# A change to a kernel

A Trainium2 kernel in raw Bass. Each change is traced through the code before it is run; then its result is given, and at the end why.

## The inputs

From the reference program:

~~~python
kernel_name = 'mk_adj_resnorm_d4_adj_256_a24c0c'
~~~

The reference program's inputs, by name, type and shape:

~~~text
x: float32 [4096, 256]
adj: int32 [4096, 4096]
L0_gnn_W: float32 [4, 256, 64]
L0_gnn_a: float32 [4, 128, 1]
L1_gnn_W: float32 [256, 256]
L1_gnn_a1: float32 [64]
L1_gnn_a2: float32 [64]
L2_gnn_W: float32 [256, 256]
L2_gnn_a_src: float32 [256, 1]
L2_gnn_a_dst: float32 [256, 1]
L2_gnn_W_bcdt: float32 [256, 384]
L2_gnn_b_bcdt: float32 [384]
L2_gnn_abp_w: float32 [128, 256]
L2_gnn_abp_b: float32 [256]
L2_gnn_cp_w: float32 [128, 1]
L2_gnn_cp_b: float32 [1]
L2_gnn_W_hz: float32 [256, 1024]
L2_gnn_b_hz: float32 [1024]
L2_gnn_out_w: float32 [512, 256]
L2_gnn_out_b: float32 [256]
L2_gnn_fe1_w: float32 [256, 512]
L2_gnn_fe1_b: float32 [512]
L2_gnn_fe_ln_g: float32 [512]
L2_gnn_fe_ln_b: float32 [512]
L2_gnn_fe2_w: float32 [512, 256]
L2_gnn_fe2_b: float32 [256]
L2_gnn_A: float32 [128]
L2_gnn_D: float32 [1]
L2_gnn_g1_w: float32 [512, 512]
L2_gnn_g1_b: float32 [512]
L2_gnn_g_ln_g: float32 [512]
L2_gnn_g_ln_b: float32 [512]
L2_gnn_g2_w: float32 [512, 256]
L2_gnn_g2_b: float32 [256]
L2_gnn_ln_g: float32 [256]
L2_gnn_ln_b: float32 [256]
L3_gnn_W: float32 [256, 256]
L3_gnn_b: float32 [256]
L3_gnn_a: float32 [256, 1]
~~~

## The kernel

This version passes the check below. Parts that the changes do not touch are left out, as marked.

~~~python
from contextlib import ExitStack
import concourse.bass as bass
from concourse import mybir
ds = bass.ds
ALU = mybir.AluOpType
ACT = mybir.ActivationFunctionType
AX = mybir.AxisListType
RMAX = bass.bass_isa.ReduceOp.max
F32 = mybir.dt.float32
BF16 = mybir.dt.bfloat16
FP8 = mybir.dt.float8e4
U8 = mybir.dt.uint8
U32 = mybir.dt.uint32
I32 = mybir.dt.int32
P = 128
N = 4096
F = 256
T = N // P
QT = 4
QUADS = T // QT
H = 4
D = F // H
C = D + 1
PARTS = 3
KW = PARTS * C
GT = 4
GI = GT * P
NG = N // GI
BITS = 8
Q = T // BITS
WORDS = GI // 4
ONE = 0x40404040
BIG = 2.0 ** 60
SLOPES = (0.01, 0.2, 0.2)
# ... lines 35 to 41 stand in the diff
DI = 512
SD = 128
ET = 2
EI = ET * P
# ... lines 46 to 53 stand in the diff
    def enter(self, i, per):
        self.base, self.per, self.local = self.start + i * per, per, 0
    def settle(self):
        self.start += self.local
        self.base, self.local = self.start, 0
# ... lines 59 to 62 left out
    def next(self):
        self.local += 1
        return self.base + self.local
def gnn_kernel(nc, A, out, last_layer=3):
    with ExitStack() as ctx:
        def sb(name, shape, dt=F32):
            return ctx.enter_context(nc.sbuf_tensor(name, shape, dt))
        def sem(name):
            return ctx.enter_context(nc.semaphore(name))
        packed = sb("packed", [P, Q, N // 4], U32)
# ... lines 73 to 78 left out
        edge = rings[:, 0:2 * Q * WORDS].rearrange("p (s q w) -> p s q w", s=2, q=Q)
        pos = ring[:, 0]
        neg = ring[:, 1]
        srow = sb("srow", [P, 2, GI])
        arena = sb("arena", [P, T * F])
        weights = sb("weights", [P, 2, F + 2 * H])
        avec = sb("avec", [P, 2, F])
        bvec = sb("bvec", [P, F])
        scores = sb("scores", [P, 2 * H, T])
        kscores = sb("kscores", [P, H, T])
        kpass = sb("kpass", [P, 2, T])
        emul = sb("emul", [P, 2, H, T])
        cmul = sb("cmul", [P, 2, H, T])
        zrow = sb("zrow", [P, 3, H, T])
        smax = sb("smax", [P, 2, H])
# ... lines 94 to 101 left out
        minus_half, minus_one = exponents[:, 0:1], exponents[:, 1:1 + GT].unsqueeze(2)
        credits = sb("credits", [P, 16])
        ident = sb("ident", [P, P])
# ... lines 105 to 116 stand in the diff
        xT = xT.rearrange("p (t k n) -> p t k n", t=QT, k=2)
        proom = vtmp_pool[:, :, :, :].rearrange("p a n c -> p (a n c)")
        class Room:
            def __init__(self, view):
                self.view, self.at = view, 0
            def take(self, *shape):
                n = 1
                for d in shape:
                    n *= d
                piece = self.view[:, self.at:self.at + n]
                self.at += n
                assert self.at <= self.view.shape[1]
                names = "abc"[:len(shape)]
# ... lines 130 to 142 stand in the diff
        row = {name: room.take(w) for name, w in row_widths.items()}
        hatt, hs2, henh, gate, fused = (room.take(ET, F) for _ in range(5))
        whs = room.take(ET, F)
        room = Room(rroom)
        whT, hsT, uT = room.take(2, EI), room.take(2, EI), room.take(4, EI)
        bcdt, baT = room.take(ET, 3 * SD), room.take(EI)
        room = Room(aroom)
        z_tanh, h_part = room.take(2, EI), room.take(2, EI)
        room = Room(sroom)
        z_part, dt_exp = room.take(2, EI), room.take(ET, SD)
        room = Room(proom)
        ba, c_prod, est, base = room.take(ET, SD), room.take(SD), room.take(3, ET, 16), room.take(ET, F)
        wide_g = Room(sums[:, :, :, :, :].rearrange("p a t k c -> p (a t k c)")).take(ET, DI)
# ... lines 156 to 161 stand in the diff
        attn_dram = nc.dram_tensor("attn_dram", [N, F], F32)[:, :]
        bank = [ctx.enter_context(nc.psum_tensor(f"bank{i}", [P, 512], F32)) for i in range(8)]
        src_dram = [nc.dram_tensor(f"src_dram{l}", [H * T, P], F32)[:, :] for l in range(3)]
# ... lines 165 to 169 left out
        s_packmm = sem("pack_matmul")
        s_packed = sem("packed_stored")
        s_const = sem("constants_made")
        s_dve = sem("dve_chain")
# ... lines 174 to 180 left out
        s_xtps = sem("xt_in_psum")
        s_xt = sem("xt_made")
        s_hps = sem("h_in_psum")
        s_h = sem("h_made")
# ... lines 185 to 189 left out
        s_pmax = sem("partition_max")
        s_max = sem("max_made")
        s_shift = sem("shifts_made")
        s_exps = sem("exps_made")
        s_emul = sem("layer3_weights_made")
        s_vfirst = sem("dve_values_made")
        s_vals = sem("values_made")
        s_srow = [sem("srow_loaded0"), sem("srow_loaded1")]
        s_above = sem("above_made")
        s_sides = sem("sides_made")
        s_unit = sem("unit_multiplied")
        s_sums = sem("sums_made")
# ... lines 202 to 210 stand in the diff
        E.baT_ps, E.baT, E.ab_ps, E.hsT = (sem(n) for n in ("e_baT_in_psum", "e_baT_made", "e_abT_in_psum",
                                                            "e_hsT_made"))
        E.hz_ps, E.z_tanh, E.uT = (sem(n) for n in ("e_hz_in_psum", "e_z_tanh", "e_uT_made"))
        E.out_ps, E.hs2, E.parts = sem("e_out_in_psum"), sem("e_hs2_made"), sem("e_parts_made")
# ... lines 215 to 218 left out
        E.wide_ps, E.var, E.rstd, E.norm = (sem(n) for n in ("e_wide_in_psum", "e_wide_var", "e_wide_rstd",
                                                             "e_wide_normed"))
        E.lin, E.tanh, E.silu = (sem(n) for n in ("e_wide_scaled", "e_wide_tanh", "e_wide_silu"))
        E.T_ps, E.T = sem("e_wideT_in_psum"), sem("e_wideT_made")
        E.fe2_ps, E.henh, E.g2_ps, E.gate_in, E.gate = (sem(n) for n in (
            "e_fe2_in_psum", "e_henh_made", "e_g2_in_psum", "e_gate_in", "e_gate_tanh"))
        E.fused, E.fvar, E.frstd, E.fnorm, E.x = (sem(n) for n in (
            "e_fused", "e_fused_var", "e_fused_rstd", "e_fused_normed", "e_x_made"))
        block = ctx.enter_context(nc.Block())
        SUMS = NG * H + 1
        @block.sync
        def _(sp):
# ... lines 231 to 259 left out
            def score_rows(l):
                sp.wait_ge(s_src, l + 1)
                sp.dma_start(src_dram[l], srcT[:, :]).then_inc(s_srcst, 16)
                sp.wait_ge(s_srcst, 16 * (l + 1))
                flat = src_dram[l].rearrange("a b -> (a b)")
                def load(slot, grp):
                    sp.dma_start(srow[:, slot, :], flat[ds(grp * GI, GI)].partition_broadcast(P))\
                        .then_inc(s_srow[slot], 16)
# ... lines 268 to 273 stand in the diff
                    load(1, 1)
                    with sp.Fori(0, PACKING // 2) as gg:
                        for slot in range(2):
                            for i in range(GT):
                                load_adj(gg * (2 * GT) + (PACKED_FIRST + slot * GT + i))
                            load_next(gg + 1, slot)
                    first = 1 + PACKING // 2
# ... lines 281 to 310 stand in the diff
                    sp.dma_start(r, src.partition_broadcast(P)).then_inc(E.rows, 16)
# ... lines 312 to 317 stand in the diff
                    sp.wait_ge(E.parts, g)
                    load_attention(g)
            sp.dma_start(x[:, :, :], A["x"].rearrange("(t p) f -> p t f", p=P)).then_inc(s_x, 16)
            load_weights(0)
            for half in range(2):
                sp.dma_start(adj_in[:, half, :], A["adj"][0:P, half * 2048:(half + 1) * 2048])\
                    .then_inc(s_adj[half], 16)
            with sp.Fori(1, PACKED_FIRST) as t:
# ... lines 326 to 337 stand in the diff
                sp.wait_ge(s_xmade, q * QT + (T * (last_layer + 1) + QT))
                sp.dma_start(out[ds(q * (QT * P), QT * P), :].rearrange("(t p) f -> p t f", p=P),
                             x[:, ds(q * QT, QT), :]).then_inc(s_out, 16)
            sp.wait_ge(s_out, 16 * QUADS)
        loaded_weights = [16 * 10, 16 * 19, 16 * 22, 16 * 25]
        def value_parts(eng, chain, vtmp, kind, j0, n, p, slot):
# ... lines 344 to 354 left out
            eng.tensor_tensor(rest, big, part[0], ALU.subtract).then_inc(chain.sem, 1)
# ... lines 356 to 360 left out
            return eng.tensor_tensor(part[2], rest, part[1], ALU.subtract)
        VALUE_LINKS = 4
        @block.gpsimd
# ... lines 364 to 371 stand in the diff
                               base=0, pattern=[[-1, P]], channel_multiplier=1).then_inc(s_pool, 1)
            pool.wait_ge(s_pool, chain.next())
# ... lines 374 to 392 left out
            def stage_x():
                pool.wait_ge(s_x, 16)
                with pool.Fori(0, QUADS) as q:
                    pool.wait_ge(s_xtps, q * 2 + 1)
# ... lines 397 to 403 stand in the diff
                if l < 3:
                    pool.wait_ge(s_exps, l + 1)
                else:
                    pool.wait_ge(s_emul, 1)
                with pool.Fori(0, POOL_CHUNKS[l]) as c:
                    chain.enter(c, VALUE_LINKS)
# ... lines 410 to 419 stand in the diff
                    pool.tensor_tensor(quot[:, 0], sums[:, par, :, 0, :], c[0], ALU.mult)
                    pool.tensor_tensor(quot[:, 1], sums[:, par, :, 1, :], c[1], ALU.mult)\
# ... lines 422 to 424 left out
                    pool.tensor_tensor(quot[:, 2], quot[:, 0], quot[:, 1], ALU.add).then_inc(s_pool, 1)
# ... lines 426 to 444 left out
                done.then_inc(s_quot, 1)
            def attention(l):
                kinds = 2 if l < 3 else 1
                per_group = VALUE_LINKS * kinds + (3 if l < 3 else 2)
# ... lines 449 to 455 stand in the diff
                            chain.enter(g, links)
                            if p < H - 1:
                                for kind in range(kinds):
                                    made = value_parts(pool, chain, vtmp_pool, kind, g * GT, GT, p + 1, 1 - p % 2)
                                made.then_inc(s_vals, 1)
                            quotient(l, p, g, par)
                    chain.leave(NG)
                if l < 3:
                    return
                quotient(3, H - 1, 0, 0)
                quotient(3, H - 1, 1, 1)
                make_rstd(4, 0)
                chain.settle()
                with pool.Fori(1, NG // 2) as gg:
                    chain.enter(gg - 1, 2 * (2 + 1))
                    for par in range(2):
                        quotient(3, H - 1, gg * 2 + par, par)
                        make_rstd(4, gg * 2 + (par - 1))
                chain.leave(NG // 2 - 1)
                make_rstd(4, QUADS - 1)
                chain.settle()
            def rstd(stats, waits, at, signal):
                pool.wait_ge(waits, at)
                pool.nop(nofuse=True)
                pool.tensor_scalar(stats[:, 8:9], stats[:, 7:8], EPS, None, ALU.add).then_inc(s_pool, 1)
                pool.wait_ge(s_pool, chain.next())
# ... lines 482 to 488 stand in the diff
                        pool.wait_ge(E.norm, at + (t + 1))
                        pool.tensor_tensor(tiles[:, t, :], tiles[:, t, :], row[gain], ALU.mult).then_inc(s_pool, 1)
                        pool.wait_ge(s_pool, chain.next())
                        pool.tensor_tensor(tiles[:, t, :], tiles[:, t, :], row[shift], ALU.add).then_inc(E.lin, 1)
# ... lines 493 to 534 left out
            for l in range(last_layer + 1):
                if l == 3:
                    dense2()
                if l > 0:
                    rstd_of_quads(l)
# ... lines 540 to 547 stand in the diff
                rstd_of_quads(last_layer + 1)
        @block.scalar
        def _(act):
            def dense(l, q):
                for half in range(2):
                    act.wait_ge(s_xtps, q * 2 + (l * 2 * QUADS + half + 2))
                    act.activation(xT[:, 2 * half:2 * half + 2].rearrange("p t k n -> p (t k n)"), bank[half][:, :],
                                   ACT.Copy).then_inc(s_xt, 1)
# ... lines 556 to 571 left out
            def elu_exp(q):
                act.wait_ge(s_elumin, q + 1)
                act.activation(ex, low, ACT.Exp).then_inc(s_eluexp, 1)
            def stats(l):
                if l < 3:
                    act.wait_ge(s_srcps, l + 1)
# ... lines 578 to 584 stand in the diff
                else:
                    act.activation(emul[:, 0, 0, :], emul[:, 0, 0, :], ACT.Exp).then_inc(s_exps, 1)
            def attention(l):
                with act.Fori(0, H // 2) as pp:
                    for slot in range(2):
                        p = pp * 2 + slot
                        act.activation(kpass[:, slot:slot + 1, :], kscores[:, ds(p, 1), :], ACT.Copy)\
                            .then_inc(s_kpass, 1)
                        act.wait_ge(s_kpass, p + (l * H + 1))
                        act.nop(nofuse=True)
                        with act.Fori(0, NG // 2) as gg:
                            for par in range(2):
                                act.wait_ge(s_srow[par], (p * (NG // 2) + gg + (l * H * NG // 2 + 1)) * 16)
                                act.nop(nofuse=True)
                                for k in range(BITS):
                                    act.wait_ge(s_sides, (p * NG + gg * 2) * BITS
                                                + (l * H * UNITS + par * BITS + k - 1 + CREDIT))
                                    act.nop(nofuse=True)
                                    for q in range(Q):
                                        last = act.activation(
# ... lines 605 to 610 stand in the diff
                    for t in range(ET):
                        act.wait_ge(E.T_ps, at + (t + 1))
                        act.activation(wideT[:, t].rearrange("p k n -> p (k n)"), bank[(7, 5)[t]][:, :],
                                       ACT.Copy, scale=scale).then_inc(E.T, 1)
                def tanhs(at, out_tiles, tiles):
                    for t in range(ET):
                        act.wait_ge(E.lin, at + (t + 1))
                        act.activation(out_tiles[t], tiles[:, t, :], ACT.Tanh, scale=0.5).then_inc(E.tanh, 1)
# ... lines 619 to 666 left out
            for l in range(last_layer + 1):
# ... lines 668 to 680 left out
                    tanh_rows(QUADS - 1)
                else:
# ... lines 683 to 690 stand in the diff
                with act.Fori(0, QUADS) as q:
                    elu_exp(q)
        @block.tensor
        def _(pe):
            def dense(l, q):
                for half in range(2):
                    for i in (2 * half, 2 * half + 1):
                        pe.wait_ge(s_xmade, q * QT + (l * T + i + 1))
# ... lines 699 to 710 left out
            def pack(t):
                for half in range(2):
# ... lines 713 to 721 left out
                    last.then_inc(s_packmm, 1)
            def src_rows(l):
                pe.wait_ge(s_h, T * (l + 1) + 1)
                pe.transpose(bank[4][:, 0:P], scores[:, 0:H, :].rearrange("p h t -> p (h t)"), ident[:, :])\
# ... lines 726 to 732 stand in the diff
                        first, final = (k == 0 and q == 0), (k == BITS - 1 and q == Q - 1)
                        for it in range(GT):
                            acc = bank[GT * par + it]
                            rows = slice(it * P, (it + 1) * P)
# ... lines 737 to 744 left out
                    last.then_inc(s_unit, 1)
                    if packing is not None and k % 2 == 0:
                        pack(packing + k // 2)
            def one_pass(l, slot, p):
                pe.wait_ge(s_vals, p * NG + (values_before(l) + POOL_CHUNKS[l]))
# ... lines 750 to 760 stand in the diff
                            one_pass(l, slot, pp * 2 + slot)
                    return
                pe.wait_ge(s_vals, POOL_CHUNKS[0])
                for begin, end in ((0, PACKING), (PACKING, NG)):
                    with pe.Fori(begin, end) as g:
                        pe.wait_ge(s_sums, g + 2)
                        pe.nop(nofuse=True)
                        group(0, 0, 0, g, g * GT + PACKED_FIRST if begin == 0 else None)
# ... lines 769 to 774 stand in the diff
                    for k in range(len(lhsT)):
                        last = pe.matmul(dst, lhsT[k], rhs[k], start=(k == 0), stop=(k == len(lhsT) - 1))
                    return last
                def rows(m, t):
# ... lines 779 to 790 left out
                def step(i, new, old):
# ... lines 792 to 851 left out
                    if new:
# ... lines 853 to 859 left out
                        for t in range(ET):
                            pe.wait_ge(E.T, T_count(i, 2) + (t + 1))
# ... lines 862 to 864 left out
                with pe.Fori(1, EG) as i:
                    step(i, True, True)
# ... lines 867 to 873 stand in the diff
                    dense2()
                pe.wait_ge(s_wfix, l + 1)
                with pe.Fori(0, QUADS) as q:
                    dense(l, q)
                    if l == 0:
# ... lines 879 to 885 stand in the diff
        def _(dve):
            chain = Chain(s_dve)
            def fold_weights(l):
                dve.wait_ge(s_w, loaded_weights[l])
                for k in range(2):
                    for s in range(2):
                        if l < 3:
                            product = prod[:, s, :]
                            dve.tensor_tensor(product, weights[:, k, 0:F], avec[:, s, :], ALU.mult).then_inc(s_dve, 1)
                            dve.wait_ge(s_dve, chain.next())
                            col = F + s * H
                            if l < 2:
                                dve.tensor_reduce(weights[:, k, col:col + H],
                                                  product.rearrange("p (h d) -> p h d", h=H), AX.X, ALU.add)\
# ... lines 900 to 909 stand in the diff
                for half in range(2):
                    dve.wait_ge(s_adj[half], (t + 1) * 16)
                    dve.wait_ge(s_packmm, t * 2 + (half + 1))
                    dve.tensor_scalar(adj_bf[:, half, :], adj_in[:, half, :], 0, None, ALU.is_gt)\
                        .then_inc(s_adjbf, 1)
            def store_packed(t):
                for half in range(2):
                    dve.wait_ge(s_packmm, t * 2 + (half + 1 + CREDIT))
# ... lines 918 to 992 left out
            def tanh_in(q):
                dve.wait_ge(s_h, q * QT + (3 * T + 1 + QT))
                dve.tensor_tensor(low, h[:, ds(q * QT, QT), :], bvec[:, :].unsqueeze(1).to_broadcast([P, QT, F]),
                                  ALU.add).then_inc(s_tanhin, 1)
            def tanh_scores(q):
                dve.wait_ge(s_tanh, q + 1)
                dve.tensor_tensor(low, ex, avec[:, 0:1, :].to_broadcast([P, QT, F]), ALU.mult).then_inc(s_dve, 1)
                dve.wait_ge(s_dve, chain.next())
                dve.tensor_reduce(scores[:, H, ds(q * QT, QT)], low, AX.X, ALU.add).then_inc(s_dve, 1)
                dve.wait_ge(s_dve, chain.next())
            def rest_of_first_values(l):
                with dve.Fori(POOL_CHUNKS[l], FIRST_CHUNKS) as c:
# ... lines 1005 to 1011 stand in the diff
                    dve.wait_ge(s_h, T * (l + 1) + 1)
                src, dst = scores[:, 0:H, :], scores[:, H:H + n, :]
                dve.tensor_reduce(smax[:, 0, 0:n], dst, AX.X, ALU.max).then_inc(s_pmax, 1)
                dve.wait_ge(s_max, l + 1)
                top = smax[:, 1, 0:n].unsqueeze(2).to_broadcast([P, n, T])
                shifted = dve.tensor_tensor(emul[:, 0, 0:n, :], dst, top, ALU.subtract)
                if l == 3:
                    shifted.then_inc(s_shift, 1)
                    dve.tensor_scalar(zrow[:, 0, 0, :], scores[:, 0, :], 0.0, None, ALU.not_equal).then_inc(s_dve, 1)
# ... lines 1021 to 1040 left out
                dve.tensor_scalar(kscores[:, :, :], dst, BIG, None, ALU.mult).then_inc(s_shift, 1)
                chain.settle()
                dve.wait_ge(s_exps, l + 1)
                with dve.Fori(0, FIRST_CHUNKS) as c:
                    chain.enter(c, VALUE_LINKS + 1)
                    value_parts(dve, chain, vtmp_dve, 1, c * CHUNK, CHUNK, 0, 0).then_inc(s_dve, 1)
                    dve.wait_ge(s_dve, chain.next())
                chain.leave(FIRST_CHUNKS)
# ... lines 1049 to 1065 stand in the diff
                    dve.nop(nofuse=True)
                    for i in range(QT):
                        last = dve.bn_stats(lnst[:, i, 0:6], x[:, ds(q * QT + i, 1), :].squeeze(1))
# ... lines 1069 to 1081 left out
            def group(l, g, gg, par, banks_before, packing=None, norm=None):
                if norm is None:
                    chain.enter(g, LINKS[l])
# ... lines 1085 to 1091 stand in the diff
                    if l == 3:
                        dve.wait_ge(s_unit, unit - 1 + CREDIT)
                        dve.tensor_scalar(edge[:, r], words, shift[0], ONE, shift[1], ALU.bitwise_and)\
                            .then_inc(s_sides, 1)
                    else:
# ... lines 1097 to 1099 left out
                        dve.wait_ge(s_above, unit + 1)
# ... lines 1101 to 1117 left out
            def attention(l):
                if l == 0:
                    for begin, end in ((0, PACKING // 2), (PACKING // 2, NG // 2)):
                        with dve.Fori(begin, end) as gg:
                            for par in range(2):
                                group(0, gg * 2 + par, gg, par, 0,
                                      gg * (2 * GT) + (PACKED_FIRST + par * GT) if begin == 0 else None)
                    evacuate(0, 0, 1, NG)
                    group(0, NG, 0, 0, None)
                    group(0, NG + 1, 0, 1, 0)
                    one_pass(0, 1, 1)
                    with dve.Fori(2, H) as p:
                        one_pass(0, p)
                elif l < 3:
                    with dve.Fori(0, H) as p:
                        one_pass(l, p)
                else:
                    with dve.Fori(0, H - 1) as p:
                        one_pass(l, p)
                    last_pass = (H - 1) * NG
                    for par in range(2):
                        group(3, last_pass + par, 0, par, 1 - par)
                    with dve.Fori(1, NG // 2) as gg:
                        for par in range(2):
                            group(3, gg * 2 + (last_pass + par), gg, par, 1 - par, norm=gg * 2 + (par - 2))
                    chain.leave(NG - 2)
                    evacuate(3, 1, 1, H * NG)
                    for q in (QUADS - 2, QUADS - 1):
                        for k in range(BITS):
                            output_norm(q, k)
                    chain.settle()
                    return
                if LINKS[l]:
# ... lines 1151 to 1156 stand in the diff
                dve.wait_ge(s_dve, chain.next())
                dve.tensor_scalar(ecol[:, 24:25], c_cp, 1.0, None, ALU.add).then_inc(s_dve, 1)
                dve.wait_ge(s_dve, chain.next())
                dve.tensor_scalar(c_d_twice, c_d, 2.0, None, ALU.mult)
                dve.tensor_scalar(c_hz_half, c_hz[:, 4:8], 0.5, None, ALU.mult).then_inc(E.ready, 1)
# ... lines 1162 to 1164 left out
                def stats(tile, st, signal):
                    n = tile.shape[-1]
                    dve.bn_stats(st[:, 0:6], tile).then_inc(s_dve, 1)
                    dve.wait_ge(s_dve, chain.next())
                    dve.nop(nofuse=True)
                    dve.bn_aggr(st[:, 6:8], st[:, 0:6]).then_inc(signal, 1)
# ... lines 1171 to 1286 left out
            dve.memset(credits[:, 2:3], 0.0).then_inc(s_sums, 1)
            for l in range(last_layer + 1):
                if l == 3:
                    dense2()
                fold_weights(l)
                if l == 0:
# ... lines 1293 to 1305 stand in the diff
    import numpy as _np
# ... lines 1307 to 1320 left out
~~~

## The check

Each version is built for the chip and then run in the instruction-level simulator with its race detector on. The run must end, and the outputs must be finite and agree with the reference within bounds. A version can fail by a data race, a semaphore race, a deadlock, NaN or inf, wrong values, a read of memory that it has not written, or a refusal by the build. The simulator fills memory that was never written with NaN and refuses most reads of bytes that still belong to an earlier tile. The race detector takes semaphore waits and drains, with what follows from them, as order. Queue order serves between TensorE's matmuls and transposes, except in the row-tile case below; on another engine it does not order a compute instruction's write after an earlier compute instruction's read, whatever the distance. It also counts as data races, when nothing orders them, two engines on one PSUM bank and 32-partition quadrant, reads included; two matmuls from different row tiles of one tiling mode into one bank and quadrant; and two Pool instructions in which different Q7 cores both read or both write the same 16 partitions, the cores being counted from each operand's start partition. A wait on an engine's compute instruction covers its earlier compute instructions. Most reads of SBUF or PSUM bytes last written under another tensor's name are refused, padding included.

## Change 1, to the kernel above

~~~diff
--- before.py
+++ after.py
@@ -35,7 +35,7 @@
 EPS = 1e-5
 CHUNK = 8
 FIRST_CHUNKS = T // CHUNK
-POOL_CHUNKS = {0: 3, 1: 3, 2: 3, 3: 1}
+POOL_CHUNKS = {0: 3, 1: 3, 3: 1}
 UNITS = NG * BITS
 PACKED_FIRST = QUADS
 PACKING = (T - PACKED_FIRST) // GT
@@ -46,8 +46,15 @@
 EG = T // ET
 CREDIT = 2
 NORM_LINKS = {1: 4, 2: 2, 3: 1, 4: 2}
+TURN = {0: 0, 1: 1, 3: 2}
 def values_before(l):
-    return sum(POOL_CHUNKS[m] + (H - 1) * NG for m in range(l))
+    return sum(POOL_CHUNKS[m] + (H - 1) * NG for m in TURN if m < l)
+def first_values_until(l):
+    return sum(FIRST_CHUNKS - POOL_CHUNKS[m] for m in TURN if m <= l)
+B2 = 1.0 - SLOPES[2]
+UP, DOWN = 2.0 ** 80, 2.0 ** -80
+ROW_CAP, COL_CAP = 90.0, 70.0
+VW = F + 1
 class Chain:
     def __init__(self, sem):
         self.sem, self.start, self.local, self.base = sem, 0, 0, 0
@@ -105,12 +112,14 @@
         powers = sb("powers", [P, BITS, P], BF16)
         adj_in = arena[:, 0:4096].bitcast(I32).rearrange("p (s n) -> p s n", s=2)
         adj_bf = arena[:, 4096:6144].bitcast(BF16).rearrange("p (s n) -> p s n", s=2)
-        attn2 = arena[:, :].rearrange("p (t f) -> p t f", f=F)
         packed_bytes = packed[:, :, :].bitcast(U8)
         vroom = values[:, :, :, :].rearrange("p s t c -> p (s t c)").bitcast(F32)
         rroom = rings[:, :].bitcast(F32)
         aroom = above[:, :, :, :].rearrange("p s q n -> p (s q n)").bitcast(F32)
         sroom = srow[:, :, :].rearrange("p s n -> p (s n)")
+        attn_out = rroom[:, CHUNK * 2 * C:CHUNK * 2 * C + 2 * GT * F].rearrange("p (o t f) -> p o t f", o=2, t=GT)
+        v2 = vroom[:, 0:T * VW].rearrange("p (q k c) -> p q k c", q=Q, k=BITS)
+        w2 = vroom[:, T * VW:T * VW + 2 * Q * GI].rearrange("p (r q n) -> p r q n", r=2, q=Q)
         tiles_room = vroom[:, T * KW:]
         low, ex, xs, xT = (tiles_room[:, i * QT * F:(i + 1) * QT * F] for i in range(4))
         low, ex, xs = (m.rearrange("p (t f) -> p t f", t=QT) for m in (low, ex, xs))
@@ -130,13 +139,14 @@
                 if len(shape) == 1:
                     return piece
                 return piece.rearrange(f"p ({' '.join(names)}) -> p {' '.join(names)}", **dict(zip(names, shape)))
-        room = Room(vroom)
+        room = Room(arena[:, :])
         m_fe1, m_fe2 = room.take(2, DI), room.take(4, F)
         m_bcdt, m_abp = room.take(2, 3 * SD), room.take(F)
         m_hz, m_out = room.take(2, 2 * DI), room.take(4, F)
-        m_g1, m_g2 = room.take(4, DI), room.take(4, F)
+        m_g1 = room.take(4, DI)
+        room = Room(vroom)
+        m_g2 = room.take(4, F)
         wide, wide_tanh, wideT = room.take(ET, DI), room.take(ET, DI), room.take(ET, 4, P)
-        room = Room(arena[:, :])
         row_widths = {"b_bcdt": 3 * SD, "cp_w": SD, "out_b": F, "fe1_b": DI, "fe_ln_g": DI, "fe_ln_b": DI,
                       "fe2_b": F, "g1_b": DI, "g_ln_g": DI, "g_ln_b": DI, "g2_b": F, "ln_g": F, "ln_b": F,
                       "A": SD}
@@ -156,6 +166,8 @@
         wide_g_tanh = [powers[:, :, :].bitcast(F32).rearrange("p k n -> p (k n)")[:, 0:DI],
                        quot[:, :, :, :].rearrange("p a t c -> p (a t c)")[:, 0:DI]]
         ecol = sb("ecol", [P, 32])
+        inv2 = sb("inv2", [P, 2, GT])
+        f2, q2 = cmul[:, 0, 0, :], cmul[:, 1, 0, :]
         c_abp, c_hz, c_hz_half = ecol[:, 0:2], ecol[:, 2:10], ecol[:, 10:14]
         c_d, c_cp, top_dt, sum_dt, inv_dt, one_c = (ecol[:, i:i + 1] for i in (14, 15, 16, 18, 20, 22))
         c_d_twice = ecol[:, 28:29]
@@ -202,9 +214,16 @@
         s_quot = sem("quotients_made")
         s_out = sem("out_stored")
         s_kpass = sem("pass_scores_made")
+        s2_row = sem("l2_row_shifted")
+        s2_rowexp = sem("l2_row_exp")
+        s2_w = sem("l2_weights_made")
+        s2_unit = sem("l2_unit_multiplied")
+        s2_inv = sem("l2_sums_inverted")
+        s2_out = sem("l2_quotients_made")
+        s2_stored = sem("l2_rows_stored")
         class E:
             pass
-        E.weights, E.rows, E.stored = sem("e_weights_loaded"), sem("e_rows_loaded"), sem("e_attention_stored")
+        E.weights, E.rows = sem("e_weights_loaded"), sem("e_rows_loaded")
         E.hatt, E.whs, E.ready = sem("e_attention_loaded"), sem("e_wh_staged"), sem("e_constants_ready")
         E.whT_ps, E.whT = sem("e_whT_in_psum"), sem("e_whT_made")
         E.bc_ps, E.top, E.exp, E.ba = (sem(n) for n in ("e_bcdt_in_psum", "e_dt_max", "e_dt_exp", "e_ba_made"))
@@ -268,6 +287,10 @@
                 def load_next(gg, slot):
                     sp.wait_ge(s_above, (gg * 2 + (l * H * NG + slot - 1)) * BITS)
                     load(slot, gg * 2 + slot)
+                if l == 2:
+                    load(0, 0)
+                    load(1, 1)
+                    return load
                 first = 0
                 if l == 0:
                     load(0, 0)
@@ -281,30 +304,28 @@
                 with sp.Fori(first, H * NG // 2) as gg:
                     for slot in range(2):
                         load_next(gg, slot)
-            def dense2():
-                def store(begin, end):
-                    sp.dma_start(attn_dram[:, begin:end].rearrange("(t p) f -> p t f", p=P),
-                                 attn2[:, :, begin:end]).then_inc(E.stored, 16)
+            def dense2(load_row):
                 def load(*matrices):
                     for name, m in matrices:
                         sp.dma_start(m, A[f"L2_gnn_{name}"].rearrange("(k p) f -> p k f", p=P))\
                             .then_inc(E.weights, 16)
-                sp.wait_ge(s_quot, 3 * H * NG - NG + CREDIT)
-                store(0, F - D)
-                sp.wait_ge(s_vals, values_before(3))
-                sp.wait_ge(s_unit, (3 * H - 1) * UNITS + CREDIT)
-                load(("W_bcdt", m_bcdt), ("fe1_w", m_fe1), ("W_hz", m_hz), ("fe2_w", m_fe2), ("out_w", m_out))
-                sp.wait_ge(s_quot, 3 * H * NG + CREDIT)
-                store(F - D, F)
-                sp.wait_ge(s_unit, 3 * H * UNITS + CREDIT)
-                load(("g1_w", m_g1), ("g2_w", m_g2))
+                load(("W_bcdt", m_bcdt), ("fe1_w", m_fe1), ("W_hz", m_hz), ("fe2_w", m_fe2), ("out_w", m_out),
+                     ("g1_w", m_g1))
                 sp.dma_start(m_abp, A["L2_gnn_abp_w"]).then_inc(E.weights, 16)
+                for g in range(NG):
+                    if g + 2 < NG:
+                        sp.wait_ge(s2_w, (g + 1) * BITS)
+                        load_row(g % 2, g + 2)
+                    sp.wait_ge(s2_out, g + 1 + CREDIT)
+                    sp.dma_start(attn_dram[g * GI:(g + 1) * GI, :].rearrange("(t p) f -> p t f", p=P),
+                                 attn_out[:, g % 2]).then_inc(s2_stored, 16)
+                sp.wait_ge(s2_unit, UNITS + CREDIT)
+                load(("g2_w", m_g2))
                 for name, c in (("abp_b", c_abp), ("b_hz", c_hz)):
                     sp.dma_start(c, A[f"L2_gnn_{name}"].rearrange("(c p) -> p c", p=P),
                                  allow_slow_non_contiguous=True).then_inc(E.rows, 16)
                 for name, c in (("D", c_d), ("cp_b", c_cp)):
                     sp.dma_start(c, A[f"L2_gnn_{name}"].partition_broadcast(P)).then_inc(E.rows, 16)
-                sp.wait_ge(E.stored, 32)
                 for name, r in row.items():
                     src = A[f"L2_gnn_{name}"]
                     src = src[:, 0] if name == "cp_w" else src
@@ -312,6 +333,7 @@
                 def load_attention(g):
                     sp.dma_start(hatt, attn_dram[ds(g * EI, EI), :].rearrange("(t p) f -> p t f", p=P))\
                         .then_inc(E.hatt, 16)
+                sp.wait_ge(s2_stored, 16 * NG)
                 load_attention(0)
                 with sp.Fori(1, EG) as g:
                     sp.wait_ge(E.T_ps, g * (3 * ET) - 2 * ET + ET)
@@ -326,12 +348,12 @@
                 load_adj(t)
             for l in range(4):
                 if l < 3:
-                    score_rows(l)
+                    load_row = score_rows(l)
                 if l < min(3, last_layer):
                     sp.wait_ge(s_h, T * (l + 1) + 1)
                     load_weights(l + 1)
                 if l == 2:
-                    dense2()
+                    dense2(load_row)
                 if l == last_layer:
                     break
             with sp.Fori(0, QUADS) as q:
@@ -364,8 +386,8 @@
         def _(pool):
             chain = Chain(s_pool)
             pool.memset(exponents[:, 1:1 + GT], -1.0)
-            for i, signal in enumerate((s_quot, s_quot)):
-                pool.memset(credits[:, i:i + 1], 0.0).then_inc(signal, 1)
+            for i, signal in enumerate((s_quot, s_quot, s2_out, s2_out)):
+                pool.memset(credits[:, 12 + i:13 + i], 0.0).then_inc(signal, 1)
             pool.memset(ident[:, :], 0.0).then_inc(s_pool, 1)
             pool.wait_ge(s_pool, chain.next())
             pool.affine_select(out=ident[:, :], in_=ident[:, :], compare_op=ALU.not_equal, fill=1.0,
@@ -397,7 +419,7 @@
                     pool.nop(nofuse=True)
                     pool.tensor_copy(xs, x[:, ds(q * QT, QT), :]).then_inc(s_xmade, QT)
             def global_max(l):
-                n = H if l < 3 else 1
+                n = H if l < 2 else 1
                 pool.wait_ge(s_pmax, l + 1)
                 pool.partition_all_reduce(smax[:, 1, 0:n], smax[:, 0, 0:n], P, RMAX).then_inc(s_max, 1)
             def first_values(l):
@@ -410,10 +432,9 @@
                     value_parts(pool, chain, vtmp_pool, 0, c * CHUNK, CHUNK, 0, 0).then_inc(s_vals, 1)
                 chain.leave(POOL_CHUNKS[l])
             def quotient(l, p, g, par):
-                target = attn2 if l == 2 else h
-                pool.wait_ge(s_sums, p * NG + g + (l * SUMS + 3))
+                pool.wait_ge(s_sums, p * NG + g + (TURN[l] * SUMS + 3))
                 pool.nop(nofuse=True)
-                dst = target[:, ds(g * GT, GT), ds(p * D, D)]
+                dst = h[:, ds(g * GT, GT), ds(p * D, D)]
                 if l < 3:
                     c = [cmul[:, s, ds(p, 1), ds(g * GT, GT)].rearrange("p a n -> p n a")
                          .to_broadcast([P, GT, C]) for s in range(2)]
@@ -449,7 +470,7 @@
                 for p in range(H if l < 3 else H - 1):
                     links = per_group - (0 if p < H - 1 else VALUE_LINKS * kinds)
                     if p < H - 1:
-                        pool.wait_ge(s_unit, p * UNITS + (CREDIT + l * H * UNITS))
+                        pool.wait_ge(s_unit, p * UNITS + (CREDIT + TURN[l] * H * UNITS))
                     with pool.Fori(0, NG // 2) as gg:
                         for par in range(2):
                             g = gg * 2 + par
@@ -482,7 +503,6 @@
                 pool.nop(nofuse=True)
                 pool.tensor_tensor(stats[:, 9:10], stats[:, 8:9], minus_half, ALU.pow).then_inc(signal, 1)
             def dense2():
-                pool.wait_ge(E.stored, 32)
                 pool.wait_ge(E.rows, 16 * (4 + len(row)))
                 def scale_wide(at, tiles, gain, shift):
                     for t in range(ET):
@@ -540,8 +560,9 @@
                 else:
                     stage_x()
                 global_max(l)
-                first_values(l)
-                attention(l)
+                if l != 2:
+                    first_values(l)
+                    attention(l)
             if last_layer == 2:
                 dense2()
             if last_layer < 3:
@@ -578,7 +599,10 @@
                     act.activation(srcT[:, :], bank[4][:, 0:P], ACT.Copy).then_inc(s_src, 1)
                 act.wait_ge(s_shift, l + 1)
                 e, c = (m[:, :, :, :].rearrange("p k h t -> p k (h t)") for m in (emul, cmul))
-                if l < 3:
+                if l == 2:
+                    act.activation(emul[:, 1, 0, :], emul[:, 1, 0, :], ACT.Exp)
+                    act.activation(emul[:, 0, 0, :], emul[:, 0, 0, :], ACT.Exp, scale=0.5).then_inc(s_exps, 1)
+                elif l < 3:
                     act.activation(e[:, 1], e[:, 0], ACT.Exp, scale=SLOPES[l])
                     act.activation(e[:, 0], e[:, 0], ACT.Exp)
                     act.activation(c, c, ACT.Exp).then_inc(s_exps, 1)
@@ -605,6 +629,22 @@
                                             above[:, k % 2, q, :], srow[:, par, :], ACT.Relu, scale=BIG,
                                             bias=kpass[:, slot, q * BITS + k:q * BITS + k + 1], saturate=False)
                                     last.then_inc(s_above, 1)
+            def row_exp(g):
+                act.wait_ge(s2_row, g + 1)
+                act.activation(srow[:, g % 2, :], srow[:, g % 2, :], ACT.Exp, scale=B2 / 2).then_inc(s2_rowexp, 1)
+            def attention2():
+                row_exp(0)
+                for g in range(NG):
+                    if g + 1 < NG:
+                        row_exp(g + 1)
+                    if g >= 2:
+                        act.wait_ge(s2_stored, 16 * (g - 1))
+                    act.wait_ge(s2_inv, g + 1)
+                    act.nop(nofuse=True)
+                    for it in range(GT):
+                        last = act.activation(attn_out[:, g % 2, it, :], bank[GT * (g % 2) + it][:, 0:F], ACT.Copy,
+                                              scale=inv2[:, g % 2, it:it + 1])
+                    last.then_inc(s2_out, 1)
             def dense2():
                 act.wait_ge(E.ready, 1)
                 def copy_T(at, scale):
@@ -683,8 +723,10 @@
                     with act.Fori(0, QUADS) as q:
                         dense(l, q)
                 stats(l)
-                if l < 3:
+                if l < 2:
                     attention(l)
+                elif l == 2:
+                    attention2()
             if last_layer == 2:
                 dense2()
             if last_layer == 0:
@@ -726,7 +768,7 @@
                     .then_inc(s_srcps, 1)
             def group(l, slot, par, at, packing=None):
                 for k in range(BITS):
-                    pe.wait_ge(s_sides, at * BITS + (l * H * UNITS + k + 1 + CREDIT))
+                    pe.wait_ge(s_sides, at * BITS + (TURN[l] * H * UNITS + k + 1 + CREDIT))
                     pe.nop(nofuse=True)
                     for q in range(Q):
                         v = values[:, slot, q * BITS + k, :]
@@ -750,11 +792,11 @@
                 pe.nop(nofuse=True)
                 with pe.Fori(0, NG // 2) as gg:
                     for par in range(2):
-                        pe.wait_ge(s_sums, p * NG + gg * 2 + (l * SUMS + par + 1))
+                        pe.wait_ge(s_sums, p * NG + gg * 2 + (TURN[l] * SUMS + par + 1))
                         pe.nop(nofuse=True)
                         group(l, slot, par, p * NG + gg * 2 + par)
             def attention(l):
-                pe.wait_ge(s_vfirst, sum(FIRST_CHUNKS - POOL_CHUNKS[m] for m in range(l + 1)))
+                pe.wait_ge(s_vfirst, first_values_until(l))
                 if l > 0:
                     with pe.Fori(0, H // 2) as pp:
                         for slot in range(2):
@@ -769,6 +811,20 @@
                 pe.wait_ge(s_sums, NG + 2)
                 for p in range(1, H):
                     one_pass(0, p % 2, p)
+            def attention2():
+                with pe.Fori(0, NG // 2) as gg:
+                    for par in range(2):
+                        pe.wait_ge(s2_out, gg * 2 + (par - 1 + CREDIT))
+                        pe.nop(nofuse=True)
+                        for k in range(BITS):
+                            pe.wait_ge(s2_w, gg * (2 * BITS) + (par * BITS + k + 1))
+                            pe.nop(nofuse=True)
+                            for q in range(Q):
+                                for it in range(GT):
+                                    last = pe.matmul(bank[GT * par + it][:, 0:VW],
+                                                     w2[:, k % 2, q, it * P:(it + 1) * P], v2[:, q, k, :],
+                                                     start=(k == 0 and q == 0), stop=(k == BITS - 1 and q == Q - 1))
+                            last.then_inc(s2_unit, 1)
             def dense2():
                 pe.wait_ge(E.weights, 16 * 8)
                 def product(dst, lhsT, rhs):
@@ -867,7 +923,7 @@
                 step(EG, False, True)
             pe.wait_ge(s_const, 2)
             pe.wait_ge(s_x, 16)
-            for i, signal in enumerate((s_unit, s_unit, s_packmm, s_packmm, s_xtps)):
+            for i, signal in enumerate((s_unit, s_unit, s_packmm, s_packmm, s_xtps, s2_unit, s2_unit)):
                 pe.transpose(bank[i][:, 0:P], ident[:, :], ident[:, :]).then_inc(signal, 1)
             for l in range(last_layer + 1):
                 if l == 3:
@@ -879,7 +935,10 @@
                         pack(q)
                 if l < 3:
                     src_rows(l)
-                attention(l)
+                if l == 2:
+                    attention2()
+                else:
+                    attention(l)
             if last_layer == 2:
                 dense2()
         @block.vector
@@ -900,10 +959,9 @@
                                     .then_inc(s_dve, 1)
                                 dve.wait_ge(s_dve, chain.next())
                             else:
-                                for hd in range(H):
-                                    dve.tensor_reduce(weights[:, k, col + hd:col + hd + 1], product,
-                                                      AX.X, ALU.add).then_inc(s_dve, 1)
-                                    dve.wait_ge(s_dve, chain.next())
+                                dve.tensor_reduce(weights[:, k, col:col + 1], product,
+                                                  AX.X, ALU.add).then_inc(s_dve, 1)
+                                dve.wait_ge(s_dve, chain.next())
                 chain.settle()
                 dve.memset(credits[:, 8 + l:9 + l], 0.0).then_inc(s_wfix, 1)
             def convert(t):
@@ -1005,7 +1063,73 @@
                     chain.enter(c - POOL_CHUNKS[l], VALUE_LINKS)
                     value_parts(dve, chain, vtmp_dve, 0, c * CHUNK, CHUNK, 0, 0).then_inc(s_vfirst, 1)
                 chain.leave(FIRST_CHUNKS - POOL_CHUNKS[l])
-                dve.wait_ge(s_vfirst, sum(FIRST_CHUNKS - POOL_CHUNKS[m] for m in range(l + 1)))
+                dve.wait_ge(s_vfirst, first_values_until(l))
+            def stats2():
+                dve.wait_ge(s_h, T * 3 + 1)
+                dve.tensor_reduce(smax[:, 0, 0:1], scores[:, H:H + 1, :], AX.X, ALU.max).then_inc(s_pmax, 1)
+                dve.wait_ge(s_max, 3)
+                dve.nop(nofuse=True)
+                dve.tensor_scalar(emul[:, 0, 0, :], scores[:, H, :], smax[:, 1, 0:1], None, ALU.subtract)\
+                    .then_inc(s_dve, 1)
+                dve.wait_ge(s_dve, chain.next())
+                dve.tensor_scalar(emul[:, 1, 0, :], emul[:, 0, 0, :], -B2 / 2, COL_CAP, ALU.mult, ALU.min)\
+                    .then_inc(s_shift, 1)
+                shift_row(0, 0)
+                dve.wait_ge(s_exps, 3)
+                dve.nop(nofuse=True)
+                dve.scalar_tensor_tensor(out=q2, in0=emul[:, 1, 0, :], scalar=DOWN, in1=emul[:, 1, 0, :],
+                                         op0=ALU.mult, op1=ALU.mult)
+                dve.scalar_tensor_tensor(out=f2, in0=emul[:, 0, 0, :], scalar=UP, in1=emul[:, 0, 0, :],
+                                         op0=ALU.mult, op1=ALU.mult).then_inc(s_dve, 1)
+                dve.wait_ge(s_dve, chain.next())
+                dve.tensor_copy(v2[:, :, :, F:VW], f2.rearrange("p (q k) -> p q k", q=Q).unsqueeze(3))
+                square_row(0, 0)
+            def shift_row(g, par):
+                dve.wait_ge(s_srow[par], (g // 2 + (H * NG + 1)) * 16)
+                dve.nop(nofuse=True)
+                dve.tensor_scalar(srow[:, par, :], srow[:, par, :], smax[:, 1, 0:1], ROW_CAP, ALU.add, ALU.min)\
+                    .then_inc(s2_row, 1)
+            def square_row(g, par):
+                dve.wait_ge(s2_rowexp, g + 1)
+                dve.nop(nofuse=True)
+                dve.scalar_tensor_tensor(out=srow[:, par, :], in0=srow[:, par, :], scalar=DOWN, in1=srow[:, par, :],
+                                         op0=ALU.mult, op1=ALU.mult).then_inc(s_dve, 1)
+                dve.wait_ge(s_dve, chain.next())
+            def invert2(g, par):
+                dve.wait_ge(s2_unit, (g + 1) * BITS + CREDIT)
+                for it in range(GT):
+                    last = dve.reciprocal(inv2[:, par, it:it + 1], bank[GT * par + it][:, F:VW])
+                last.then_inc(s2_inv, 1)
+            def attention2():
+                for g in range(NG):
+                    par = g % 2
+                    for k in range(BITS):
+                        unit = g * BITS + k
+                        r = k % 2
+                        shift = (6 - k, ALU.logical_shift_left) if k <= 6 else (1, ALU.logical_shift_right)
+                        if g == 0:
+                            f = f2.rearrange("p (q k) -> p q k", q=Q)[:, :, k:k + 1].to_broadcast([P, Q, F])
+                            dve.tensor_tensor(v2[:, :, k, 0:F], h[:, :, :].rearrange("p (q k) f -> p q k f", q=Q)[:, :, k, :],
+                                              f, ALU.mult)
+                        dve.tensor_scalar(edge[:, r], packed[:, :, g * WORDS:(g + 1) * WORDS], shift[0], ONE, shift[1],
+                                          ALU.bitwise_and).then_inc(s_dve, 1)
+                        dve.wait_ge(s_dve, chain.next())
+                        dve.wait_ge(s2_unit, unit - 1 + CREDIT)
+                        dve.nop(nofuse=True)
+                        for q in range(Q):
+                            last = dve.scalar_tensor_tensor(out=w2[:, r, q, :], in0=srow[:, par, :],
+                                                            scalar=q2[:, q * BITS + k:q * BITS + k + 1],
+                                                            in1=edge[:, r, q, :].bitcast(FP8),
+                                                            op0=ALU.max, op1=ALU.mult)
+                        last.then_inc(s2_w, 1)
+                        if k == 1 and g > 0:
+                            invert2(g - 1, 1 - par)
+                        if k == 3 and g + 1 < NG:
+                            shift_row(g + 1, 1 - par)
+                        if k == 5 and g + 1 < NG:
+                            square_row(g + 1, 1 - par)
+                invert2(NG - 1, 1)
+                chain.settle()
             def stats(l):
                 n = H if l < 3 else 1
                 if l < 3:
@@ -1049,17 +1173,17 @@
                 rest_of_first_values(l)
             def evacuate(l, half, slot, count):
                 kinds = 2 if l < 3 else 1
-                dve.wait_ge(s_unit, count * BITS + (l * H * UNITS + CREDIT))
-                dve.wait_ge(s_quot, count + (l * H * NG + CREDIT - 1))
+                dve.wait_ge(s_unit, count * BITS + (TURN[l] * H * UNITS + CREDIT))
+                dve.wait_ge(s_quot, count + (TURN[l] * H * NG + CREDIT - 1))
                 for it in range(GT):
                     parts = bank[GT * half + it][:, 0:kinds * KW].rearrange("p (k a c) -> p k c a", k=kinds, a=PARTS)
                     last = dve.tensor_reduce(sums[:, slot, it, 0:kinds, :], parts, AX.X, ALU.add)
                 last.then_inc(s_sums, 1)
-            LINKS = {0: 2 * BITS, 1: 2 * BITS, 2: 2 * BITS, 3: 0}
+            LINKS = {0: 2 * BITS, 1: 2 * BITS, 3: 0}
             def output_norm(q, k):
                 xq, hq = (m[:, ds(q * QT, QT), :] for m in (x, h))
                 if k == 2:
-                    dve.wait_ge(s_quot, q + (4 * H * NG - NG + 1 + CREDIT))
+                    dve.wait_ge(s_quot, q + (3 * H * NG - NG + 1 + CREDIT))
                     dve.tensor_tensor(xq, xq, hq, ALU.add).then_inc(s_dve, 1)
                 elif k == 3:
                     dve.wait_ge(s_dve, chain.next())
@@ -1085,7 +1209,7 @@
                 else:
                     chain.enter(norm, 2)
                 for k in range(BITS):
-                    unit = g * BITS + (l * H * UNITS + k)
+                    unit = g * BITS + (TURN[l] * H * UNITS + k)
                     r = k % 2
                     shift = (6 - k, ALU.logical_shift_left) if k <= 6 else (1, ALU.logical_shift_right)
                     words = packed[:, :, ds(gg * (2 * WORDS) + par * WORDS, WORDS)]
@@ -1151,6 +1275,7 @@
                     chain.leave(H * NG)
                 evacuate(l, 1, 1, H * NG)
             def dense2():
+                dve.wait_ge(s2_stored, 16 * NG)
                 dve.wait_ge(E.rows, 16 * (4 + len(row)))
                 dve.tensor_tensor(row["b_bcdt"][:, 2 * SD:], row["b_bcdt"][:, 2 * SD:], row["A"], ALU.add)\
                     .then_inc(s_dve, 1)
@@ -1293,13 +1418,18 @@
                     with dve.Fori(0, QUADS) as t:
                         pack(t)
                 else:
-                    dve.wait_ge(s_quot, l * H * NG + CREDIT)
+                    if l < 3:
+                        dve.wait_ge(s_quot, l * H * NG + CREDIT)
                     between(l)
-                stats(l)
-                attention(l)
+                if l == 2:
+                    stats2()
+                    attention2()
+                else:
+                    stats(l)
+                    attention(l)
             if last_layer == 2:
                 dense2()
-            if last_layer < 3:
+            if last_layer < 2:
                 dve.wait_ge(s_quot, (last_layer + 1) * H * NG + CREDIT)
                 between(last_layer + 1)
 def kernel(**inputs):
~~~

### Trace

1. Hunks in order.
- Constants: `POOL_CHUNKS` loses 2; `TURN`, `first_values_until`, the caps and `VW` = 257 are added.
- Views: `attn_out` in `rings`, `v2` and `w2` in `values`; dense2 matrices move to `arena`, rows move to `vroom`; `inv2`, `f2`, `q2` are added.
- Seven `s2_*` semaphores are added; `E.stored` goes.
- SP: layer 2 loads score rows itself, stores eight blocks under `s2_stored`, and loads matrices early.
- Pool: two `s2_out` credits; layer 2 has no values or quotients.
- ACT: exponents, `row_exp`, and scaled copies from PSUM.
- PE: `attention2` into banks 0-3 and 4-7; two `s2_unit` credits.
- DVE: `stats2`, `shift_row`, `square_row`, `invert2`, `attention2`, and counts by `TURN`.

2. Do the new views fit? `v2` takes 32*257 = 8224 words and `w2` takes 2*4*512 = 4096, in all 12320. In four-byte words, two slots of 32*195 give 12480; the declaration is left out. The new `vroom` list is 1024+3072 for `m_g2` and the wide tiles, 4992 for rows, 2560 for five tiles and 512 for `whs`: 12160. `arena` is 8192 words: 1024+1024+768+256+2048+1024+2048 = 8192, exact. `attn_out` spans words 1040 to 3088 of `rings`, beyond `edge`, which ends at 1024. The size of `rings` is left out.

3. Does `v2` overwrite something still read? It reaches past word 6240, into `low` and `ex`, and `w2` behind it covers the rest of `ex`, `xs` and `xT`. `stats2` begins with `dve.wait_ge(s_h, T * 3 + 1)`, after the layer's dense work. Layer 1's PE reads precede that too. Closed by that wait.

4. Are the layer-3 counts right? Layer 2 makes no `s_unit`, `s_sides`, `s_quot` or `s_sums` increments in its new code, and `TURN[3]` = 2 replaces 3. Output norm uses `3 * H * NG - NG + 1 + CREDIT`, which matches three contributing layers. The extra increment in `SUMS` per layer lies in left-out lines, so its place cannot be confirmed.

5. Score rows. Layers 0 and 1 put 16 loads each on either slot, 32 in all. `shift_row(0,0)` waits (0+33)*16, `shift_row(2,0)` waits 34*16, `shift_row(7,1)` waits 36*16. The slots have separate semaphores. The load of row 2 waits `s2_w` >= 8, after all DVE reads of row 0 in slot 0. The load for g=7 waits `s2_w` >= 48, after group 5. The in-place chain is `s2_row`, `s2_rowexp`, then `s_dve`. This closes.

6. `w2` and `edge`. At unit 2, slot 0 is written after `s2_unit` >= 3: two credits and unit 0. At unit 63 the wait is 64, so units 0..61 are done. This closes for `w2`. `edge[:, r]` at unit u is rewritten by DVE after its own read at u-2; does anything order them? Unit u-1's `tensor_scalar` increments `s_dve` and is waited on, and it stands after the reads of u-2. A wait on an engine's compute instruction covers its earlier compute instructions. Closed.

7. Banks. PE group 0 waits `s2_out` >= 1, group 1 waits 2, group 2 waits 3 (output 0 done), group 7 waits 8 (outputs 0..5 done). `invert2(g)` waits `(g + 1) * BITS + CREDIT`, the end of PE group g, and ACT reads after `s2_inv`. DVE and ACT therefore do not meet in one bank. `inv2` slot 0 is rewritten for g=2 only after PE group 2, which waited for output 0. ACT's copy of bank 4 into `srcT` precedes `s_exps`, which precedes the first `s2_w`. Closed.

8. Can the engines block? DVE inverts g-1 at k=1 of group g, needing PE units only through g-1. ACT runs `row_exp(g+1)` before output g; DVE supplies `s2_row` at k=3 of group g, before `invert2(g)`. SP issues row g+1 in its trip g-1, after output g-2, which DVE allowed in group g-1. No cycle appears.

9. Operands. `dve.reciprocal` and ACT each read one PSUM input; the `scale` is a [P,1] SBUF value. `w2` and `v2` are both fp32 views. A 257-column matmul fits in one bank. Nothing illegal shows.

10. The store ring. ACT does `if g >= 2: act.wait_ge(s2_stored, 16 * (g - 1))` before rewriting `attn_out[:, g % 2]`. SP does `sp.wait_ge(s2_out, g + 1 + CREDIT)` and then a DMA with `.then_inc(s2_stored, 16)`. Can two stores be in flight when ACT waits?
- Store 0 is issued once `s2_out` reaches 3, store 1 once it reaches 4.
- ACT's outputs 0 and 1 wait for no store. SP never waits on `s2_stored` before issuing store 1; its other wait there is `s2_w` >= 16 for row 3.
- At g=2 ACT waits for 16. Output 1 is already signalled or in the queue ahead, so store 1 may run beside store 0.
- Each DMA adds its 16 in parts as engines finish. The 16 may be eight from store 0 and eight from store 1, while part of `attn_out[:, 0]` is still being read, unless something else that ACT has waited for shows that store 0 has landed.

11. Does the issuing queue order them? Both are on SP. The Trainium skill's DMA page says completion is not FIFO per issuing engine, and that two DMAs in flight on one semaphore let a wait for the earlier pass through the later one's increments; it asks for one semaphore per in-flight slot. The queue does not close this.

12. Does another path order store 0 before store 1? Store 1 needs output 1, which needs `s2_inv` >= 2 and PE group 1; none of these waits for store 0. A middle trip, g=4: ACT waits 48, meaning stores 0..2, while store 3 needs only output 3, already issued. The last trip, g=7, waits 96 with store 6 free to run. The same question recurs on six waits. `s_srow` has one semaphore per slot, whereas `s2_stored` serves both slots.

13. The final waits `16 * NG` take all eight stores and are sound, for `load_attention` and for DVE's `dense2`. The `m_g2` and row loads wait `s2_unit` >= 66, after all PE reads of `v2` and `w2`. Closed.

14. Weighing. Slot reuse, banks and progress close on the printed lines. Left-out lines keep the `SUMS` credit and the size of `rings` open. The certain structural fault is `s2_stored`: a wait for the older store can be met by the newer store's increments. The possible overwrite of `attn_out` follows from it, but the ambiguous wait is met first. The forecast is a semaphore race at ACT's wait for 16 in group 2.

Verdict before the run: it fails with a semaphore race (chance of passing: 14 in 100).

### Result

The version failed with a semaphore race.

~~~text
SemaphoreRace: Activation (I-4617) waits for semaphore $148 l2_rows_stored >= 96, which can be met by SP (I-404) (incremented it to 96) and also by SP (I-406) (incremented it to 112): on hardware the wait may pass after either.
~~~

## Trying a fix

Steps 10 to 12 found this fault. The message catches the trip g=7: the wait for 96 wants store 5, which raised `l2_rows_stored` to 96, while store 6 raised it to 112. Each `attn_out` slot needs its own count, since two stores may be in flight.

~~~diff
--- before.py
+++ after.py
@@ -221,5 +221,5 @@
         s2_inv = sem("l2_sums_inverted")
         s2_out = sem("l2_quotients_made")
-        s2_stored = sem("l2_rows_stored")
+        s2_stored = [sem("l2_rows_stored0"), sem("l2_rows_stored1")]
         class E:
             pass
@@ -319,5 +319,5 @@
                     sp.wait_ge(s2_out, g + 1 + CREDIT)
                     sp.dma_start(attn_dram[g * GI:(g + 1) * GI, :].rearrange("(t p) f -> p t f", p=P),
-                                 attn_out[:, g % 2]).then_inc(s2_stored, 16)
+                                 attn_out[:, g % 2]).then_inc(s2_stored[g % 2], 16)
                 sp.wait_ge(s2_unit, UNITS + CREDIT)
                 load(("g2_w", m_g2))
@@ -334,5 +334,6 @@
                     sp.dma_start(hatt, attn_dram[ds(g * EI, EI), :].rearrange("(t p) f -> p t f", p=P))\
                         .then_inc(E.hatt, 16)
-                sp.wait_ge(s2_stored, 16 * NG)
+                for stored in s2_stored:
+                    sp.wait_ge(stored, 16 * (NG // 2))
                 load_attention(0)
                 with sp.Fori(1, EG) as g:
@@ -639,5 +640,5 @@
                         row_exp(g + 1)
                     if g >= 2:
-                        act.wait_ge(s2_stored, 16 * (g - 1))
+                        act.wait_ge(s2_stored[g % 2], 16 * (g // 2))
                     act.wait_ge(s2_inv, g + 1)
                     act.nop(nofuse=True)
@@ -1276,5 +1277,6 @@
                 evacuate(l, 1, 1, H * NG)
             def dense2():
-                dve.wait_ge(s2_stored, 16 * NG)
+                for stored in s2_stored:
+                    dve.wait_ge(stored, 16 * (NG // 2))
                 dve.wait_ge(E.rows, 16 * (4 + len(row)))
                 dve.tensor_tensor(row["b_bcdt"][:, 2 * SD:], row["b_bcdt"][:, 2 * SD:], row["A"], ALU.add)\
~~~

Store g follows output g, which now waits for store g-2 on the same semaphore, so one slot never has two stores in flight. The waits are 16 at g=2 and 3, 32 at 4 and 5, 48 at 6 and 7; each slot ends at 64, which SP and DVE both await. The patch costs one more semaphore. A data race over `rings` or a fault in layer 3 or `dense2` could still be hidden, but the printed counts close, so a pass is likelier. Chance of passing: 77 in 100.

The patched version passed the check.

The pass confirms that one count per `attn_out` slot removes the race, and that no other fault that the check can see lay behind it; the patched version was not run on a chip. The patch cures the fault. Store g+1 may still run beside store g, so it gives up no overlap and only takes one more semaphore. The two final waits, of 64 on each semaphore, were not tested apart from the rest.

## Why change 1 failed

The rule is on the Trainium skill's DMA page, and the message shows a case of it: where two DMAs in flight raise one semaphore, an intermediate count does not by itself tell which of them has landed; the page asks for one semaphore per in-flight slot. By that page a chip can be harmed too: ACT may overwrite rows still being stored (not run).

Before the change SP waited on other semaphores between its two stores of layer 2, but on no count of the stores themselves. Both raised `E.stored`, and the printed waits on it, `sp.wait_ge(E.stored, 32)` and its twin on Pool, took the full total of the two, which cannot be ambiguous.

The trace in hindsight. Steps 10 to 12 decided it: one count for both slots, no order between consecutive stores, and step 12's "The last trip, g=7, waits 96 with store 6 free to run" is the reported wait. Step 14 is false in "a semaphore race at ACT's wait for 16 in group 2": the message names the wait for 96, in group 7. The message does not show why the earlier waits were not the ones named.

Steps 2 and 4 left the sizes of `rings` and `values` and the extra `SUMS` increment to lines not printed. The patched version leaves those parts unchanged, so these doubts are settled for this check.

To carry over. When a change adds a multi-slot buffer filled or drained by DMAs that increment one semaphore, check each reuse wait against the increments that it does not count. A later DMA is safe if it is ordered after the wait, or after the completion of the DMAs that the wait counts; if it is ordered after neither, the wait can be ambiguous, even with both DMAs on one queue.
